# A change to a kernel

A Trainium2 kernel in Tile. Each change is traced through the code before it is run; then its result is given, and at the end why.

## The kernel

This version passes the check below.

~~~python
from contextlib import ExitStack
import concourse.bass as bass
import concourse.tile as tile
from concourse import mybir
from concourse.masks import make_identity
from concourse._compat import with_exitstack
F32 = mybir.dt.float32
F16 = mybir.dt.float16
BF16 = mybir.dt.bfloat16
I32 = mybir.dt.int32
U32 = mybir.dt.uint32
AF = mybir.ActivationFunctionType
ALU = mybir.AluOpType
AX = mybir.AxisListType
P = 128
N_TOK, TOK_D = 32, 300
N_MH, EMB = 20, 64
ROW = EMB + 1
D1, D2, D3 = 1024, 512, 256
PAIR = 2
BLOCK = PAIR * P
ROWS_S = N_MH + 1
GS = 6
GROUPS = 22
GP = GS * ROWS_S
TAIL = P - (GROUPS - 1) * GS
V = {1: 1000, 2: 5000, 3: 10000}
PARTNER = {1: ("oh3", 20), 2: ("oh1", 100), 3: ("oh2", 50)}
NL = {t: -(-(V[t] + PARTNER[t][1]) // P) for t in V}
BATCHES = {3: [2] * 11, 2: [4] * 5 + [2], 1: [8, 8, 6]}
PER_BANK = {3: 1, 2: 2, 1: 8}
G_O4 = TOK_D
G_W = TOK_D + EMB
G_E = G_W + 4
G_COLS = G_E + 6 * EMB
SLOT = {"e1": 0, "e2": 1, "e3": 2, "o1": 3, "o2": 4, "o3": 5}
PLACES = {3: ("e3", "o2"), 2: ("e2", "o1"), 1: ("e1", "o3")}
TOK_GROUP = 4
IDX_TILES = 2
TOKIDX_TILES = 8
def merge(main, side):
    tm = sum(w for w, _ in main) or 1.0
    ts = sum(w for w, _ in side) or 1.0
    i = j = 0
    am = as_ = 0.0
    while i < len(main) or j < len(side):
        if j >= len(side) or (i < len(main) and am / tm <= as_ / ts):
            am += main[i][0]
            main[i][1]()
            i += 1
        else:
            as_ += side[j][0]
            side[j][1]()
            j += 1
@with_exitstack
def kernel_body(
    ctx: ExitStack,
    tc: tile.TileContext,
    idx_tok: bass.AP,
    idx_mh: bass.AP,
    cst: bass.AP,
    off: bass.AP,
    word: bass.AP,
    oh4: bass.AP,
    tab1: bass.AP,
    tab2: bass.AP,
    tab3: bass.AP,
    tabo: bass.AP,
    w1: bass.AP,
    b1: bass.AP,
    w2: bass.AP,
    b2: bass.AP,
    w3: bass.AP,
    b3: bass.AP,
    wd: bass.AP,
    bd: bass.AP,
    out: bass.AP,
):
    nc = tc.nc
    NT = out.shape[0] // P
    M1, M2 = D1 // P, D2 // P
    const = ctx.enter_context(tc.tile_pool(name="const", bufs=1))
    idxp = ctx.enter_context(tc.tile_pool(name="idx", bufs=2))
    tmpp = ctx.enter_context(tc.tile_pool(name="tmp", bufs=1))
    tokp = ctx.enter_context(tc.tile_pool(name="tok", bufs=5))
    gp = ctx.enter_context(tc.tile_pool(name="g", bufs=4))
    hotp = ctx.enter_context(tc.tile_pool(name="hot", bufs=3))
    cntp = ctx.enter_context(tc.tile_pool(name="cnt", bufs=1))
    ps_c = ctx.enter_context(tc.tile_pool(name="ps_c", bufs=3, space=bass.MemoryType.PSUM))
    ps_s = ctx.enter_context(tc.tile_pool(name="ps_s", bufs=2, space=bass.MemoryType.PSUM))
    ps_t = ctx.enter_context(tc.tile_pool(name="ps_t", bufs=1, space=bass.MemoryType.PSUM))
    ps_h = ctx.enter_context(tc.tile_pool(name="ps_h", bufs=2, space=bass.MemoryType.PSUM))
    chunk_rows = [
        [(0, 128)],
        [(128, 256)],
        [(256, 300), (684, 748)],
        [(300, 428)],
        [(428, 556)],
        [(556, 684)],
    ]
    chunk_k = [sum(b - a for a, b in rows) for rows in chunk_rows]
    NK = len(chunk_rows)
    tok_tiles = {}
    def tok_index(i):
        q = i // TOKIDX_TILES
        if q not in tok_tiles:
            n = min(TOKIDX_TILES, NT - q * TOKIDX_TILES)
            it = idxp.tile([P, TOKIDX_TILES, N_TOK + 1], I32, name="it")
            nc.sync.dma_start(
                out=it[:, :n, :], in_=idx_tok[:, q * TOKIDX_TILES : q * TOKIDX_TILES + n, :]
            )
            tok_tiles[q] = it
        return tok_tiles[q][:, i % TOKIDX_TILES, :].bitcast(U32)
    tok_index(0)
    cst_sb = const.tile([P, 5], F32, name="cst_sb")
    nc.sync.dma_start(out=cst_sb, in_=cst)
    off_sb = const.tile([P, IDX_TILES * 3 * GROUPS], I32, name="off_sb")
    nc.sync.dma_start(out=off_sb, in_=off)
    n_iota = NL[3] * GS
    iota_i = tmpp.tile([P, n_iota], I32, name="iota_i")
    nc.gpsimd.iota(iota_i, pattern=[[1, n_iota]], base=0, channel_multiplier=0)
    iota = const.tile([P, n_iota], F16, name="iota")
    nc.vector.tensor_copy(iota, iota_i)
    ident = const.tile([P, P], F32, name="ident")
    make_identity(nc, ident)
    mh_tiles = {}
    def mh_index(i):
        q = i // IDX_TILES
        if q not in mh_tiles:
            shape = [GP, IDX_TILES, 3, GROUPS]
            raw = tmpp.tile(shape, I32, name="raw")
            nc.sync.dma_start(out=raw, in_=idx_mh[:, q * IDX_TILES : (q + 1) * IDX_TILES])
            v = tmpp.tile(shape, I32, name="v")
            n = IDX_TILES * 3 * GROUPS
            nc.vector.tensor_tensor(
                v.rearrange("p a b c -> p (a b c)"),
                raw.rearrange("p a b c -> p (a b c)"),
                off_sb[:GP],
                ALU.add,
            )
            hl = tmpp.tile([GP, 2, n], I32, name="hl")
            vf = v.rearrange("p a b c -> p (a b c)")
            nc.vector.tensor_scalar(hl[:, 0, :], vf, P - 1, None, ALU.bitwise_and)
            nc.vector.tensor_scalar(hl[:, 1, :], vf, 7, None, ALU.logical_shift_right)
            hl16 = idxp.tile([GP, 2, n, 2], F16, name="hl16")
            nc.vector.tensor_copy(hl16[:, 0], hl[:, 0, :].unsqueeze(2).to_broadcast([GP, n, 2]))
            nc.vector.tensor_scalar(
                hl16[:, 1],
                hl[:, 1, :].unsqueeze(2).to_broadcast([GP, n, 2]),
                float(GS),
                cst_sb[:GP, 0:1],
                ALU.mult,
                ALU.add,
            )
            mh_tiles[q] = hl16.rearrange("p k (a b c) e -> p k a b c e", a=IDX_TILES, b=3)
        return mh_tiles[q][:, :, i % IDX_TILES]
    mh_index(0)
    tabs, tabo_sb = {}, const.tile([P, 3, 3, EMB], BF16, name="tabo_sb")
    for t in (3, 2, 1):
        tabs[t] = const.tile([P, NL[t], 3 * ROW], BF16, name=f"tab{t}_sb")
    def split(dst3, src):
        nc.scalar.activation(dst3(0), src, AF.Copy)
        nc.vector.tensor_tensor(src, src, dst3(0), ALU.subtract)
        nc.scalar.activation(dst3(1), src, AF.Copy)
        nc.vector.tensor_tensor(dst3(2), src, dst3(1), ALU.subtract)
    CH = 10
    with tc.tile_pool(name="stage", bufs=4) as stp:
        for t, src in ((3, tab3), (2, tab2), (1, tab1)):
            for c in range(0, NL[t], CH):
                n = min(CH, NL[t] - c)
                st = stp.tile([P, CH, ROW], F32, name="st")
                nc.sync.dma_start(
                    out=st[:, :n, :],
                    in_=src[:, c * ROW : (c + n) * ROW].rearrange("p (c d) -> p c d", d=ROW),
                )
                tb = tabs[t][:, c : c + n, :]
                emb = tb[:, :, 0 : 3 * EMB].rearrange("p c (l d) -> p c l d", d=EMB)
                split(lambda l: emb[:, :, l, :], st[:, :n, 0:EMB])
                split(lambda l: tb[:, :, 3 * EMB + l : 3 * EMB + l + 1], st[:, :n, EMB:ROW])
        st = stp.tile([P, CH, ROW], F32, name="st")
        so = st[:, 0:3, 0:EMB]
        nc.sync.dma_start(out=so, in_=tabo.rearrange("p (t d) -> p t d", d=EMB))
        split(lambda l: tabo_sb[:, :, l, :], so)
    w1_sb = const.tile([P, NK, D1], F32, name="w1_sb")
    for k, rows in enumerate(chunk_rows):
        at = 0
        for a, b in rows:
            nc.sync.dma_start(out=w1_sb[at : at + b - a, k, :], in_=w1[a:b, :])
            at += b - a
    w2_sb = const.tile([P, M1, D2], F32, name="w2_sb")
    nc.sync.dma_start(out=w2_sb, in_=w2.rearrange("(k p) m -> p k m", p=P))
    w3_sb = const.tile([P, M2, D3], F32, name="w3_sb")
    nc.sync.dma_start(out=w3_sb, in_=w3.rearrange("(k p) m -> p k m", p=P))
    wd_sb = const.tile([P, D3], F32, name="wd_sb")
    nc.sync.dma_start(out=wd_sb, in_=wd.to_broadcast([P, D3]))
    b3_sb = const.tile([P, D3], F32, name="b3_sb")
    nc.sync.dma_start(out=b3_sb, in_=b3.to_broadcast([P, D3]))
    b1_sb = const.tile([P, M1], F32, name="b1_sb")
    nc.sync.dma_start(out=b1_sb, in_=b1)
    b2_sb = const.tile([P, M2], F32, name="b2_sb")
    nc.sync.dma_start(out=b2_sb, in_=b2)
    bd_sb = const.tile([P, 1], F32, name="bd_sb")
    nc.sync.dma_start(out=bd_sb, in_=bd.to_broadcast([P, 1]))
    logits = const.tile([P, NT], F32, name="logits")
    hp = ctx.enter_context(tc.tile_pool(name="h", bufs=1))
    gs = {}
    def gather(dst, table, index):
        nc.gpsimd.indirect_dma_start(
            out=dst,
            out_offset=None,
            in_=table,
            in_offset=bass.IndirectOffsetOnAxis(ap=index, axis=0),
        )
    def token_steps(i):
        g = gp.tile([P, G_COLS], F32, name="g")
        gs[i] = g
        it = tok_index(i)
        state = {}
        def group(q):
            def run():
                rows = tokp.tile([P, TOK_GROUP * TOK_D], F32, name="tok_rows")
                for t in range(TOK_GROUP):
                    j = q * TOK_GROUP + t
                    gather(rows[:, t * TOK_D : (t + 1) * TOK_D], word, it[:, j : j + 1])
                if q == 0:
                    state["acc"] = rows
                    gather(g[:, G_O4 : G_O4 + ROW], oh4, it[:, N_TOK : N_TOK + 1])
                    return
                acc = state["acc"]
                nc.vector.tensor_add(acc, acc, rows)
                if q == N_TOK // TOK_GROUP - 1:
                    h = TOK_GROUP * TOK_D // 2
                    nc.vector.tensor_add(acc[:, 0:h], acc[:, 0:h], acc[:, h : 2 * h])
                    nc.vector.tensor_add(g[:, 0:TOK_D], acc[:, 0:TOK_D], acc[:, TOK_D : 2 * TOK_D])
            return run
        return [group(q) for q in range(N_TOK // TOK_GROUP)]
    batches = []
    for i in range(NT):
        for t in (3, 2, 1):
            at = 0
            for n in BATCHES[t]:
                batches.append((i, t, at, n))
                at += n
    built = {}
    LEAD = 2
    build_next = [0]
    def build(k):
        i, t, at, n = batches[k]
        ix = mh_index(i)[:, :, t - 1, at : at + n, :]
        hot = hotp.tile([P, 8 * P], BF16, name="hot_h")
        nc.vector.tensor_tensor(
            hot[:GP, : n * P].rearrange("p (g a e) -> p g a e", g=n, e=2),
            iota[:GP, 0:P]
            .rearrange("p (a e) -> p a e", e=2)
            .unsqueeze(1)
            .to_broadcast([GP, n, P // 2, 2]),
            ix[:, 0].unsqueeze(2).to_broadcast([GP, n, P // 2, 2]),
            ALU.is_equal,
        )
        w = NL[t] * GS
        low = hotp.tile([P, 2 * NL[3] * GS + 12], BF16, name="hot_l")
        nc.vector.tensor_tensor(
            low[:GP, : n * w].rearrange("p (g a e) -> p g a e", g=n, e=2),
            iota[:GP, 0:w]
            .rearrange("p (a e) -> p a e", e=2)
            .unsqueeze(1)
            .to_broadcast([GP, n, w // 2, 2]),
            ix[:, 1].unsqueeze(2).to_broadcast([GP, n, w // 2, 2]),
            ALU.is_equal,
        )
        built[k] = (hot, low)
    counts = {}
    def count_steps(i, t):
        base = i * sum(len(b) for b in BATCHES.values())
        base += {3: 0, 2: len(BATCHES[3]), 1: len(BATCHES[3]) + len(BATCHES[2])}[t]
        w = NL[t] * GS
        cnt = cntp.tile([P, NL[t], P], BF16, name=f"cnt{t}")
        counts[t] = cnt
        steps = []
        for b, n in enumerate(BATCHES[t]):
            k = base + b
            for c in range(0, n, PER_BANK[t]):
                m = min(PER_BANK[t], n - c)
                def run(k=k, c=c, m=m, first=(c == 0)):
                    if first:
                        while build_next[0] <= min(k + LEAD, len(batches) - 1):
                            build(build_next[0])
                            build_next[0] += 1
                    at = batches[k][2]
                    hot, low = built[k]
                    ps = ps_c.tile([P, 512], F32, name="pc")
                    full = 0
                    for x in range(m):
                        lhs = hot[:, (c + x) * P : (c + x + 1) * P]
                        rhs = low[:, (c + x) * w : (c + x + 1) * w]
                        if at + c + x < GROUPS - 1:
                            nc.tensor.matmul(
                                ps[:, x * w : (x + 1) * w], lhs[:GP], rhs[:GP], start=True, stop=True
                            )
                            full += 1
                        else:
                            kk = TAIL * ROWS_S
                            nc.tensor.matmul(
                                ps[:, x * w : x * w + NL[t] * TAIL],
                                lhs[:kk],
                                rhs[:kk].rearrange("p (l s) -> p l s", s=GS)[:, :, 0:TAIL],
                                start=True,
                                stop=True,
                            )
                    s0 = (at + c) * GS
                    if full:
                        nc.scalar.activation(
                            cnt[:, :, s0 : s0 + full * GS].rearrange(
                                "p l (x s) -> p x l s", s=GS
                            ),
                            ps[:, 0 : full * w].rearrange("p (x l s) -> p x l s", x=full, s=GS),
                            AF.Copy,
                        )
                    if full < m:
                        nc.scalar.activation(
                            cnt[:, :, s0 + full * GS : P],
                            ps[:, full * w : full * w + NL[t] * TAIL].rearrange(
                                "p (l s) -> p l s", s=TAIL
                            ),
                            AF.Copy,
                        )
                steps.append((m * max(w / 2.4, 28.0), run))
        return steps
    def table_steps(i, t):
        steps = []
        state = {}
        cnt = counts[t]
        def mm(lo):
            def run():
                if lo == 0:
                    state["acc"] = ps_s.tile([P, 512], F32, name="acc")
                nc.tensor.matmul(
                    state["acc"][:, 0 : 3 * ROW],
                    cnt[:, lo, :],
                    tabs[t][:, lo, :],
                    start=(lo == 0),
                    stop=(lo == NL[t] - 1),
                )
            return run
        def finish():
            acc = state["acc"]
            g = gs[i]
            nc.tensor.matmul(
                acc[:, 3 * ROW : 3 * ROW + 3 * EMB],
                cnt[:, NL[t] - 1, :],
                tabo_sb[:, t - 1].rearrange("p l d -> p (l d)"),
                start=True,
                stop=True,
            )
            a, b = (SLOT[x] for x in PLACES[t])
            blocks = g[:, G_E:G_COLS].rearrange("p (x d) -> p x d", d=EMB)
            nc.vector.tensor_reduce(
                blocks[:, a : b + 1 : b - a, :],
                acc[:, 0 : 6 * ROW]
                .rearrange("p (x e) -> p x e", x=2)[:, :, 0 : 3 * EMB]
                .rearrange("p x (l d) -> p x d l", d=EMB),
                AX.X,
                ALU.add,
            )
            nc.vector.tensor_reduce(
                g[:, G_W + t : G_W + t + 1], acc[:, 3 * EMB : 3 * ROW], AX.X, ALU.add
            )
        for lo in range(NL[t]):
            steps.append((82.0, mm(lo)))
        steps.append((82.0, finish))
        return steps
    def chunk(g, k):
        if k < 2:
            return g[:, k * P : (k + 1) * P]
        if k == 2:
            return g[:, 2 * P : TOK_D + EMB]
        return g[:, G_E + (k - 3) * P : G_E + (k - 2) * P]
    def mlp_steps(j):
        tiles = [gs.pop(j * PAIR + s) for s in range(PAIR)]
        steps = []
        st = {}
        def trans(ks):
            def run():
                if "x" not in st:
                    st["x"] = hp.tile([P, NK, BLOCK], F32, name="x")
                x = st["x"]
                pt = ps_t.tile([P, 512], F32, name="pt")
                for c, k in enumerate(ks):
                    for s, g in enumerate(tiles):
                        at = c * BLOCK + s * P
                        nc.tensor.transpose(pt[: chunk_k[k], at : at + P], chunk(g, k), ident)
                if ks == (0, 1):
                    nc.scalar.activation(
                        x[:, 0:2, :],
                        pt.rearrange("p (k b) -> p k b", k=2),
                        AF.Copy,
                        scale=1.0 / N_TOK,
                    )
                    return
                for c, k in enumerate(ks):
                    scale = {
                        2: cst_sb[: chunk_k[2], 1:2],
                        3: 1.0 / N_MH,
                        4: cst_sb[:, 2:3],
                        5: 1.0,
                    }[k]
                    nc.scalar.activation(
                        x[: chunk_k[k], k, :],
                        pt[: chunk_k[k], c * BLOCK : (c + 1) * BLOCK],
                        AF.Copy,
                        scale=scale,
                    )
            return run
        for ks in ((0, 1), (2, 3), (4, 5)):
            steps.append((4 * 110.0, trans(ks)))
        def layer(src, dst, weights, bias, kks, n_out):
            for m in range(n_out):
                for k, kk in enumerate(kks):
                    def run(m=m, k=k, kk=kk):
                        if dst not in st:
                            st[dst] = hp.tile([P, n_out, BLOCK], F32, name=dst)
                        if k == 0:
                            st["ph"] = ps_h.tile([P, BLOCK], F32, name="ph")
                        nc.tensor.matmul(
                            st["ph"],
                            weights[:kk, k, m * P : (m + 1) * P],
                            st[src][:kk, k, :],
                            start=(k == 0),
                            stop=(k == len(kks) - 1),
                        )
                        if k == len(kks) - 1:
                            nc.scalar.activation(
                                st[dst][:, m, :], st["ph"], AF.Relu, bias=bias[:, m : m + 1]
                            )
                    steps.append((440.0, run))
        layer("x", "h1", w1_sb, b1_sb, chunk_k, M1)
        layer("h1", "h2", w2_sb, b2_sb, [P] * M1, M2)
        for s in range(PAIR):
            for k in range(M2):
                def run(s=s, k=k):
                    if k == 0:
                        st["ph"] = ps_h.tile([P, D3], F32, name="ph")
                    nc.tensor.matmul(
                        st["ph"],
                        st["h2"][:, k, s * P : (s + 1) * P],
                        w3_sb[:, k, :],
                        start=(k == 0),
                        stop=(k == M2 - 1),
                    )
                    if k == M2 - 1:
                        h3 = hp.tile([P, D3], F32, name="h3")
                        nc.vector.tensor_add(h3, st["ph"], b3_sb)
                        t3 = hp.tile([P, D3], F32, name="t3")
                        dot = hp.tile([P, 1], F32, name="dot")
                        nc.vector.scalar_tensor_tensor(
                            t3, h3, 0.0, wd_sb, ALU.max, ALU.mult
                        )
                        nc.vector.tensor_reduce(dot, t3, AX.X, ALU.add)
                        wide = hp.tile([P, 1], F32, name="wide")
                        nc.vector.tensor_reduce(
                            wide, tiles[s][:, G_W : G_W + 4], AX.X, ALU.add
                        )
                        c = j * PAIR + s
                        nc.vector.tensor_add(logits[:, c : c + 1], dot, wide)
                steps.append((440.0, run))
        return steps
    def cut(steps, n):
        total = sum(w for w, _ in steps)
        parts, acc = [[] for _ in range(n)], 0.0
        for w, f in steps:
            parts[min(int(acc / total * n), n - 1)].append((w, f))
            acc += w
        return parts
    backlog = []
    def phase(main, side, tok):
        mlp = backlog.pop(0) if backlog else []
        seq = []
        merge(
            [(w, lambda w=w, f=f: seq.append((w, f))) for w, f in main],
            [(w, lambda w=w, f=f: seq.append((w, f))) for w, f in side],
        )
        seq2 = []
        merge(
            [(w, lambda w=w, f=f: seq2.append((w, f))) for w, f in seq],
            [(w, lambda w=w, f=f: seq2.append((w, f))) for w, f in mlp],
        )
        merge(seq2, [(1.0, f) for f in tok])
    for i in range(NT + 1):
        side = []
        if i > 0:
            side = table_steps(i - 1, 2) + table_steps(i - 1, 1)
        if i < NT:
            tok = token_steps(i)
            phase(count_steps(i, 3), side, tok[:4])
        else:
            phase([], side, [])
        if i > 0 and i % PAIR == 0:
            backlog.extend(cut(mlp_steps(i // PAIR - 1), 2 * PAIR))
        if i < NT:
            main = count_steps(i, 2) + count_steps(i, 1)
            phase(main, table_steps(i, 3), tok[4:])
    while backlog:
        phase([], [], [])
    po = ps_t.tile([P, 512], F32, name="pt")
    nc.tensor.transpose(po[:NT, 0:P], logits, ident)
    y = hp.tile([NT, P], F32, name="y")
    nc.scalar.activation(y, po[:NT, 0:P], AF.Sigmoid, bias=bd_sb[:NT, :])
    nc.sync.dma_start(out=out.rearrange("(t p) o -> t (p o)", p=P), in_=y)
def kernel(**inputs):
    import numpy as np
    import concourse.bacc as bacc
    from concourse.bass_utils import run_bass_kernel_spmd
    a = {k: np.asarray(v) for k, v in inputs.items()}
    def w(name):
        return a["L0_rec_" + name]
    batch = a["r_token_idx"].shape[0]
    nt = batch // P
    laid = {}
    tok = np.concatenate([a["r_token_idx"], a["r_oh4_idx"][:, None]], axis=1)
    laid["idx_tok"] = tok.reshape(nt, P, N_TOK + 1).transpose(1, 0, 2)
    groups = []
    for t in (1, 2, 3):
        x = np.concatenate([a[f"r_mh{t}_idx"], a[f"r_{PARTNER[t][0]}_idx"][:, None]], axis=1)
        x = x.reshape(nt, P, ROWS_S)
        x = np.concatenate([x, np.zeros((nt, GROUPS * GS - P, ROWS_S), x.dtype)], axis=1)
        groups.append(x.reshape(nt, GROUPS, GP))
    laid["idx_mh"] = np.stack(groups, axis=1).transpose(3, 0, 1, 2)
    p = np.arange(P)
    cst = np.zeros((P, 5), np.float32)
    cst[:, 0] = p // ROWS_S
    cst[:, 1] = np.where(p < TOK_D - 2 * P, 1.0 / N_TOK, 1.0)
    cst[:, 2] = np.where(p < EMB, 1.0 / N_MH, 1.0)
    laid["cst"] = cst
    off = np.stack([np.where(p % ROWS_S == N_MH, V[t], 0) for t in (1, 2, 3)], axis=1)
    off = np.broadcast_to(off[:, None, :, None], (P, IDX_TILES, 3, GROUPS))
    laid["off"] = off.reshape(P, -1).astype(np.int32)
    laid["word_emb"] = w("word_emb")
    laid["oh4"] = np.concatenate([w("emb_oh4"), w("wide_oh4")], axis=1)
    ohs = []
    for t in (1, 2, 3):
        name, n = PARTNER[t]
        x = np.zeros((NL[t] * P, ROW), np.float32)
        x[: V[t], :EMB] = w(f"emb_mh{t}")
        x[: V[t], EMB:] = w(f"wide_mh{t}")
        x[V[t] : V[t] + n, EMB:] = w(f"wide_{name}")
        laid[f"tab{t}"] = x.reshape(NL[t], P, ROW).transpose(1, 0, 2).reshape(P, NL[t] * ROW)
        o = np.zeros((P, EMB), np.float32)
        at = V[t] % P
        o[at : at + n] = w(f"emb_{name}")
        ohs.append(o)
    laid["tabo"] = np.concatenate(ohs, axis=1)
    laid["W1"], laid["b1"] = w("W1"), w("b1").reshape(-1, P).T
    laid["W2"], laid["b2"] = w("W2"), w("b2").reshape(-1, P).T
    laid["W3"], laid["b3"] = w("W3"), w("b3").reshape(1, -1)
    laid["Wd"] = w("Wd").reshape(1, -1)
    laid["bd"] = w("bd").reshape(1, 1)
    nc = bacc.Bacc("TRN2", target_bir_lowering=False, num_devices=1)
    arrays, args = {}, []
    for name, x in laid.items():
        x = np.ascontiguousarray(x)
        arrays[f"in_{name}_dram"] = x
        args.append(
            nc.dram_tensor(
                f"in_{name}_dram", x.shape, mybir.dt.from_np(x.dtype), kind="ExternalInput"
            ).ap()
        )
    args.append(nc.dram_tensor("out_0_dram", (batch, 1), F32, kind="ExternalOutput").ap())
    with tile.TileContext(nc) as tc:
        kernel_body(tc, *args)
    r = run_bass_kernel_spmd(nc, [arrays], core_ids=[0])
    return r.results[0]["out_0_dram"]
~~~

## The check

Each version is built for the chip and then run in the instruction-level simulator with its race detector on. The run must end, and the outputs must be finite and agree with the reference within bounds. A version can fail by a data race, a semaphore race, a deadlock, NaN or inf, wrong values, a read of memory that it has not written, or a refusal by the build. The simulator fills memory that was never written with NaN and refuses most reads of bytes that still belong to an earlier tile. Tile gives a tile its slot at its first write; tiles of one tag take their slots in the order in which the code first writes them, while other ready work may be reordered; a deadlock over slots is found when the kernel is built.

## Change 1, to the kernel above

~~~diff
--- before.py
+++ after.py
@@ -78,6 +78,18 @@
 ):
     nc = tc.nc
     NT = out.shape[0] // P
+    issued = {}
+    def keep(ins):
+        prev = issued.get(ins.ins.engine)
+        if prev is not None:
+            tc.add_manual_dep(
+                ins.ins,
+                prev.name,
+                mybir.DependencyInfo(mybir.DependencyClass.NoSync, mybir.DependencyReason.DATA),
+                reason="issue order",
+            )
+        issued[ins.ins.engine] = ins.ins
+        return ins
     M1, M2 = D1 // P, D2 // P
     const = ctx.enter_context(tc.tile_pool(name="const", bufs=1))
     idxp = ctx.enter_context(tc.tile_pool(name="idx", bufs=2))
@@ -120,7 +132,7 @@
     iota_i = tmpp.tile([P, n_iota], I32, name="iota_i")
     nc.gpsimd.iota(iota_i, pattern=[[1, n_iota]], base=0, channel_multiplier=0)
     iota = const.tile([P, n_iota], F16, name="iota")
-    nc.vector.tensor_copy(iota, iota_i)
+    keep(nc.vector.tensor_copy(iota, iota_i))
     ident = const.tile([P, P], F32, name="ident")
     make_identity(nc, ident)
     mh_tiles = {}
@@ -132,26 +144,26 @@
             nc.sync.dma_start(out=raw, in_=idx_mh[:, q * IDX_TILES : (q + 1) * IDX_TILES])
             v = tmpp.tile(shape, I32, name="v")
             n = IDX_TILES * 3 * GROUPS
-            nc.vector.tensor_tensor(
+            keep(nc.vector.tensor_tensor(
                 v.rearrange("p a b c -> p (a b c)"),
                 raw.rearrange("p a b c -> p (a b c)"),
                 off_sb[:GP],
                 ALU.add,
-            )
+            ))
             hl = tmpp.tile([GP, 2, n], I32, name="hl")
             vf = v.rearrange("p a b c -> p (a b c)")
-            nc.vector.tensor_scalar(hl[:, 0, :], vf, P - 1, None, ALU.bitwise_and)
-            nc.vector.tensor_scalar(hl[:, 1, :], vf, 7, None, ALU.logical_shift_right)
+            keep(nc.vector.tensor_scalar(hl[:, 0, :], vf, P - 1, None, ALU.bitwise_and))
+            keep(nc.vector.tensor_scalar(hl[:, 1, :], vf, 7, None, ALU.logical_shift_right))
             hl16 = idxp.tile([GP, 2, n, 2], F16, name="hl16")
-            nc.vector.tensor_copy(hl16[:, 0], hl[:, 0, :].unsqueeze(2).to_broadcast([GP, n, 2]))
-            nc.vector.tensor_scalar(
+            keep(nc.vector.tensor_copy(hl16[:, 0], hl[:, 0, :].unsqueeze(2).to_broadcast([GP, n, 2])))
+            keep(nc.vector.tensor_scalar(
                 hl16[:, 1],
                 hl[:, 1, :].unsqueeze(2).to_broadcast([GP, n, 2]),
                 float(GS),
                 cst_sb[:GP, 0:1],
                 ALU.mult,
                 ALU.add,
-            )
+            ))
             mh_tiles[q] = hl16.rearrange("p k (a b c) e -> p k a b c e", a=IDX_TILES, b=3)
         return mh_tiles[q][:, :, i % IDX_TILES]
     mh_index(0)
@@ -159,10 +171,10 @@
     for t in (3, 2, 1):
         tabs[t] = const.tile([P, NL[t], 3 * ROW], BF16, name=f"tab{t}_sb")
     def split(dst3, src):
-        nc.scalar.activation(dst3(0), src, AF.Copy)
-        nc.vector.tensor_tensor(src, src, dst3(0), ALU.subtract)
-        nc.scalar.activation(dst3(1), src, AF.Copy)
-        nc.vector.tensor_tensor(dst3(2), src, dst3(1), ALU.subtract)
+        keep(nc.scalar.activation(dst3(0), src, AF.Copy))
+        keep(nc.vector.tensor_tensor(src, src, dst3(0), ALU.subtract))
+        keep(nc.scalar.activation(dst3(1), src, AF.Copy))
+        keep(nc.vector.tensor_tensor(dst3(2), src, dst3(1), ALU.subtract))
     CH = 10
     with tc.tile_pool(name="stage", bufs=4) as stp:
         for t, src in ((3, tab3), (2, tab2), (1, tab1)):
@@ -205,12 +217,12 @@
     hp = ctx.enter_context(tc.tile_pool(name="h", bufs=1))
     gs = {}
     def gather(dst, table, index):
-        nc.gpsimd.indirect_dma_start(
+        keep(nc.gpsimd.indirect_dma_start(
             out=dst,
             out_offset=None,
             in_=table,
             in_offset=bass.IndirectOffsetOnAxis(ap=index, axis=0),
-        )
+        ))
     def token_steps(i):
         g = gp.tile([P, G_COLS], F32, name="g")
         gs[i] = g
@@ -227,11 +239,11 @@
                     gather(g[:, G_O4 : G_O4 + ROW], oh4, it[:, N_TOK : N_TOK + 1])
                     return
                 acc = state["acc"]
-                nc.vector.tensor_add(acc, acc, rows)
+                keep(nc.vector.tensor_add(acc, acc, rows))
                 if q == N_TOK // TOK_GROUP - 1:
                     h = TOK_GROUP * TOK_D // 2
-                    nc.vector.tensor_add(acc[:, 0:h], acc[:, 0:h], acc[:, h : 2 * h])
-                    nc.vector.tensor_add(g[:, 0:TOK_D], acc[:, 0:TOK_D], acc[:, TOK_D : 2 * TOK_D])
+                    keep(nc.vector.tensor_add(acc[:, 0:h], acc[:, 0:h], acc[:, h : 2 * h]))
+                    keep(nc.vector.tensor_add(g[:, 0:TOK_D], acc[:, 0:TOK_D], acc[:, TOK_D : 2 * TOK_D]))
             return run
         return [group(q) for q in range(N_TOK // TOK_GROUP)]
     batches = []
@@ -248,7 +260,7 @@
         i, t, at, n = batches[k]
         ix = mh_index(i)[:, :, t - 1, at : at + n, :]
         hot = hotp.tile([P, 8 * P], BF16, name="hot_h")
-        nc.vector.tensor_tensor(
+        keep(nc.vector.tensor_tensor(
             hot[:GP, : n * P].rearrange("p (g a e) -> p g a e", g=n, e=2),
             iota[:GP, 0:P]
             .rearrange("p (a e) -> p a e", e=2)
@@ -256,10 +268,10 @@
             .to_broadcast([GP, n, P // 2, 2]),
             ix[:, 0].unsqueeze(2).to_broadcast([GP, n, P // 2, 2]),
             ALU.is_equal,
-        )
+        ))
         w = NL[t] * GS
         low = hotp.tile([P, 2 * NL[3] * GS + 12], BF16, name="hot_l")
-        nc.vector.tensor_tensor(
+        keep(nc.vector.tensor_tensor(
             low[:GP, : n * w].rearrange("p (g a e) -> p g a e", g=n, e=2),
             iota[:GP, 0:w]
             .rearrange("p (a e) -> p a e", e=2)
@@ -267,7 +279,7 @@
             .to_broadcast([GP, n, w // 2, 2]),
             ix[:, 1].unsqueeze(2).to_broadcast([GP, n, w // 2, 2]),
             ALU.is_equal,
-        )
+        ))
         built[k] = (hot, low)
     counts = {}
     def count_steps(i, t):
@@ -294,36 +306,36 @@
                         lhs = hot[:, (c + x) * P : (c + x + 1) * P]
                         rhs = low[:, (c + x) * w : (c + x + 1) * w]
                         if at + c + x < GROUPS - 1:
-                            nc.tensor.matmul(
+                            keep(nc.tensor.matmul(
                                 ps[:, x * w : (x + 1) * w], lhs[:GP], rhs[:GP], start=True, stop=True
-                            )
+                            ))
                             full += 1
                         else:
                             kk = TAIL * ROWS_S
-                            nc.tensor.matmul(
+                            keep(nc.tensor.matmul(
                                 ps[:, x * w : x * w + NL[t] * TAIL],
                                 lhs[:kk],
                                 rhs[:kk].rearrange("p (l s) -> p l s", s=GS)[:, :, 0:TAIL],
                                 start=True,
                                 stop=True,
-                            )
+                            ))
                     s0 = (at + c) * GS
                     if full:
-                        nc.scalar.activation(
+                        keep(nc.scalar.activation(
                             cnt[:, :, s0 : s0 + full * GS].rearrange(
                                 "p l (x s) -> p x l s", s=GS
                             ),
                             ps[:, 0 : full * w].rearrange("p (x l s) -> p x l s", x=full, s=GS),
                             AF.Copy,
-                        )
+                        ))
                     if full < m:
-                        nc.scalar.activation(
+                        keep(nc.scalar.activation(
                             cnt[:, :, s0 + full * GS : P],
                             ps[:, full * w : full * w + NL[t] * TAIL].rearrange(
                                 "p (l s) -> p l s", s=TAIL
                             ),
                             AF.Copy,
-                        )
+                        ))
                 steps.append((m * max(w / 2.4, 28.0), run))
         return steps
     def table_steps(i, t):
@@ -334,37 +346,37 @@
             def run():
                 if lo == 0:
                     state["acc"] = ps_s.tile([P, 512], F32, name="acc")
-                nc.tensor.matmul(
+                keep(nc.tensor.matmul(
                     state["acc"][:, 0 : 3 * ROW],
                     cnt[:, lo, :],
                     tabs[t][:, lo, :],
                     start=(lo == 0),
                     stop=(lo == NL[t] - 1),
-                )
+                ))
             return run
         def finish():
             acc = state["acc"]
             g = gs[i]
-            nc.tensor.matmul(
+            keep(nc.tensor.matmul(
                 acc[:, 3 * ROW : 3 * ROW + 3 * EMB],
                 cnt[:, NL[t] - 1, :],
                 tabo_sb[:, t - 1].rearrange("p l d -> p (l d)"),
                 start=True,
                 stop=True,
-            )
+            ))
             a, b = (SLOT[x] for x in PLACES[t])
             blocks = g[:, G_E:G_COLS].rearrange("p (x d) -> p x d", d=EMB)
-            nc.vector.tensor_reduce(
+            keep(nc.vector.tensor_reduce(
                 blocks[:, a : b + 1 : b - a, :],
                 acc[:, 0 : 6 * ROW]
                 .rearrange("p (x e) -> p x e", x=2)[:, :, 0 : 3 * EMB]
                 .rearrange("p x (l d) -> p x d l", d=EMB),
                 AX.X,
                 ALU.add,
-            )
-            nc.vector.tensor_reduce(
+            ))
+            keep(nc.vector.tensor_reduce(
                 g[:, G_W + t : G_W + t + 1], acc[:, 3 * EMB : 3 * ROW], AX.X, ALU.add
-            )
+            ))
         for lo in range(NL[t]):
             steps.append((82.0, mm(lo)))
         steps.append((82.0, finish))
@@ -388,14 +400,14 @@
                 for c, k in enumerate(ks):
                     for s, g in enumerate(tiles):
                         at = c * BLOCK + s * P
-                        nc.tensor.transpose(pt[: chunk_k[k], at : at + P], chunk(g, k), ident)
+                        keep(nc.tensor.transpose(pt[: chunk_k[k], at : at + P], chunk(g, k), ident))
                 if ks == (0, 1):
-                    nc.scalar.activation(
+                    keep(nc.scalar.activation(
                         x[:, 0:2, :],
                         pt.rearrange("p (k b) -> p k b", k=2),
                         AF.Copy,
                         scale=1.0 / N_TOK,
-                    )
+                    ))
                     return
                 for c, k in enumerate(ks):
                     scale = {
@@ -404,12 +416,12 @@
                         4: cst_sb[:, 2:3],
                         5: 1.0,
                     }[k]
-                    nc.scalar.activation(
+                    keep(nc.scalar.activation(
                         x[: chunk_k[k], k, :],
                         pt[: chunk_k[k], c * BLOCK : (c + 1) * BLOCK],
                         AF.Copy,
                         scale=scale,
-                    )
+                    ))
             return run
         for ks in ((0, 1), (2, 3), (4, 5)):
             steps.append((4 * 110.0, trans(ks)))
@@ -421,17 +433,17 @@
                             st[dst] = hp.tile([P, n_out, BLOCK], F32, name=dst)
                         if k == 0:
                             st["ph"] = ps_h.tile([P, BLOCK], F32, name="ph")
-                        nc.tensor.matmul(
+                        keep(nc.tensor.matmul(
                             st["ph"],
                             weights[:kk, k, m * P : (m + 1) * P],
                             st[src][:kk, k, :],
                             start=(k == 0),
                             stop=(k == len(kks) - 1),
-                        )
+                        ))
                         if k == len(kks) - 1:
-                            nc.scalar.activation(
+                            keep(nc.scalar.activation(
                                 st[dst][:, m, :], st["ph"], AF.Relu, bias=bias[:, m : m + 1]
-                            )
+                            ))
                     steps.append((440.0, run))
         layer("x", "h1", w1_sb, b1_sb, chunk_k, M1)
         layer("h1", "h2", w2_sb, b2_sb, [P] * M1, M2)
@@ -440,28 +452,28 @@
                 def run(s=s, k=k):
                     if k == 0:
                         st["ph"] = ps_h.tile([P, D3], F32, name="ph")
-                    nc.tensor.matmul(
+                    keep(nc.tensor.matmul(
                         st["ph"],
                         st["h2"][:, k, s * P : (s + 1) * P],
                         w3_sb[:, k, :],
                         start=(k == 0),
                         stop=(k == M2 - 1),
-                    )
+                    ))
                     if k == M2 - 1:
                         h3 = hp.tile([P, D3], F32, name="h3")
-                        nc.vector.tensor_add(h3, st["ph"], b3_sb)
+                        keep(nc.vector.tensor_add(h3, st["ph"], b3_sb))
                         t3 = hp.tile([P, D3], F32, name="t3")
                         dot = hp.tile([P, 1], F32, name="dot")
-                        nc.vector.scalar_tensor_tensor(
+                        keep(nc.vector.scalar_tensor_tensor(
                             t3, h3, 0.0, wd_sb, ALU.max, ALU.mult
-                        )
-                        nc.vector.tensor_reduce(dot, t3, AX.X, ALU.add)
+                        ))
+                        keep(nc.vector.tensor_reduce(dot, t3, AX.X, ALU.add))
                         wide = hp.tile([P, 1], F32, name="wide")
-                        nc.vector.tensor_reduce(
+                        keep(nc.vector.tensor_reduce(
                             wide, tiles[s][:, G_W : G_W + 4], AX.X, ALU.add
-                        )
+                        ))
                         c = j * PAIR + s
-                        nc.vector.tensor_add(logits[:, c : c + 1], dot, wide)
+                        keep(nc.vector.tensor_add(logits[:, c : c + 1], dot, wide))
                 steps.append((440.0, run))
         return steps
     def cut(steps, n):
@@ -502,9 +514,9 @@
     while backlog:
         phase([], [], [])
     po = ps_t.tile([P, 512], F32, name="pt")
-    nc.tensor.transpose(po[:NT, 0:P], logits, ident)
+    keep(nc.tensor.transpose(po[:NT, 0:P], logits, ident))
     y = hp.tile([NT, P], F32, name="y")
-    nc.scalar.activation(y, po[:NT, 0:P], AF.Sigmoid, bias=bd_sb[:NT, :])
+    keep(nc.scalar.activation(y, po[:NT, 0:P], AF.Sigmoid, bias=bd_sb[:NT, :]))
     nc.sync.dma_start(out=out.rearrange("(t p) o -> t (p o)", p=P), in_=y)
 def kernel(**inputs):
     import numpy as np
~~~

### Trace

1. Hunks in order.
 - `issued` and `keep` are new. For each engine, an instruction passed to `keep` gets a NoSync edge to the previous kept one.
 - iota copy, `mh_index`, `split`: vector and scalar instructions are wrapped (tags iota, v, hl, hl16, st, tabs).
 - `gather`: Pool indirect DMAs are wrapped (tags tok_rows, g).
 - `token_steps`, `build`: vector adds and compares are wrapped (tok_rows, g, hot_h, hot_l).
 - `count_steps`, `table_steps`: matmuls, activations and reduces are wrapped (pc, acc, cnt1 to cnt3, g).
 - `mlp_steps`: transposes, matmuls, activations and vector tail are wrapped (pt, x, h1, h2, ph, h3, t3, dot, wide, logits).
 - Final transpose and sigmoid are wrapped.
 No shape, index, pool size or operand changes.

2. Does the helper make the intended edge? `tc.add_manual_dep(ins.ins, prev.name, ...)` passes the later instruction first and the earlier one's name second. The edge therefore runs from later to earlier. It adds no semaphore increment, so data waits stay as Tile derives them. The effect is that kept instructions on one engine are issued in the order in which the Python emits them. What each builder call returns is not printed; `.ins` is taken as it is used.

3. The new risk follows from that. Previously, ready work could pass a stalled instruction. Now it cannot. For each tag, when the code emits the first write of tile n + bufs, has it already emitted the last access of tile n? If not, can that last access be stuck behind the waiting write?

4. hot_h and hot_l, bufs=3, `LEAD = 2`. First trip, k=0: builds 0, 1, 2 fill three slots. At k=1, build 3 needs slot 0, and batch 0's matmuls were emitted in earlier main steps. At a middle k, build k+2 needs the slot of k-1, whose matmuls came before. At the end, `len(batches) - 1` caps the loop. Main order survives every `merge`, so this tag closes.

5. pc has three slots, and each tile is written and read inside one `run`. acc has two slots, and each runs from `lo == 0` to `finish` in a sequential side list. cnt3 of i is written in phase iA and read in phase iB by `table_steps(i, 3)`, before phase (i+1)A. cnt2 and cnt1 are written in iB and read in (i+1)A, before (i+1)B. All of these fit program order with bufs=1.

6. x, h1, h2, bufs=1: pair j+1's part 0 is queued after pair j's part 3 has been run by `backlog.pop(0)`, so the last reads come first. h3, t3, dot and wide live in one step. ph and pt likewise follow one another. hl16, bufs=2: the third tile (i=4) needs q=0, whose builds for i=0 and 1 are long emitted. st, bufs=4: each load's splits precede the load four tiles later. No cycle here.

7. tok_rows, bufs=5: q=0's rows stay as `acc` until q=7, and each other rows tile is released by the add in its own step. Five slots cover one held tile and four moving ones. By itself this is sound.

8. g, bufs=4. The tile is requested in `token_steps(i)`, but its first write is in group q=0: `gather(g[:, G_O4 : G_O4 + ROW], oh4, ...)` on Pool. g0 to g3 take the four slots, so g4 needs g0 released. The last read of g0 is `wide, tiles[s][:, G_W : G_W + 4]` at s=0, k=3, on the vector engine.

9. When is that read emitted? `mlp_steps(0)` joins the backlog after phase 2A, as `cut(..., 4)`. It has 3 transpose steps, 8·6=48, 4·8=32 and 2·4=8: 91 steps of weight 440. `int(acc / total * 4)` gives indices 0–22, 23–45, 46–68, 69–90. The parts are consumed in phases 2B, 3A, 3B and 4A. Index 86 holds the s=0 reduce, so it is the 18th of 22 steps in phase 4A.

10. Where is g4's first write? Phase 4A also receives `tok[:4]` of i=4. In `merge(seq2, ...)`, one seq2 step goes first, then token group 0, because am/tm is then above 0. Group 1 follows once about 25% of seq2's weight is out, group 2 at about 50%, group 3 at about 75%. The s=0 reduce is reached only when am/tm of the main list passes 17/22, about 77% of seq2. So groups 1 and 2 are certainly emitted before it.

11. Pool order in 4A: four row gathers of group 0, the oh4 gather into g4, four row gathers of group 1. The oh4 gather cannot get a slot until g0 is released. Under `keep`, group 1's gathers must issue after it.

12. Vector order in 4A: group 1's `keep(nc.vector.tensor_add(acc, acc, rows))`, later group 2's add, later the s=0 `wide` reduce. The add reads rows that group 1's gathers write.

13. Does the loop close? The g4 gather waits for the release of g0. That waits for the `wide` reduce. The reduce is held behind group 1's add. The add needs group 1's gathers. Those are held behind the g4 gather. Every link is either data, slot or a new edge, so it is a cycle on every schedule. Before the change the reduce could pass the add, since it needs only g0 and its own slot for `wide`; group 1's gathers could also pass the g4 gather.

14. Does the trip exist? It needs NT of at least 5. `NT = out.shape[0] // P`, and the batch size is not printed. `TOKIDX_TILES = 8` with a two-slot index pool and the `min(TOKIDX_TILES, NT - ...)` tail are sized for more than four tiles. With NT=4 there would be no fifth g and no cycle.

15. Remaining places: the final transpose and sigmoid follow every logits write in code order. Setup splits alternate scalar and vector in their data order, so the edges agree with the data. No value, PSUM access or memory bound is altered, hence no race or wrong number is in prospect.

16. Weighing: the only fault found is the cycle over the g slot at i=4, between Pool's order and the vector engine's order. It would show when the kernel is built and the scheduler finds no issuable instruction. The forecast is deadlock, with the unprinted batch size as the main doubt.

Verdict before the run: it deadlocks (chance of passing: 9 in 100).

### Result

The version deadlocked.

~~~text
DeadlockException: Deadlock detected!
Tile it_9022 (needed by I-9023, InstDMACopy from kernel.py::121) is waiting for a slot of tag 'it' (without tag= or offset=, a tile's tag is its name) of pool 'idx' (bufs=2); all of that tag's slots are held by it_4528, it_88.
Tile g_2281 (needed by I-2305, InstDMACopy from kernel.py::220) is waiting for a slot of tag 'g' (without tag= or offset=, a tile's tag is its name) of pool 'g' (bufs=4); all of that tag's slots are held by g_1203, g_1731, g_283, g_714.
Tile raw_4472 (needed by I-4473, InstDMACopy from kernel.py::144) is waiting for a slot of tag 'raw' (without tag= or offset=, a tile's tag is its name) of pool 'tmp' (bufs=1); all of that tag's slots are held by raw_3349.
If the tiles on a line above must be live at the same time, raise bufs= for their tag or give some of them another tag.
  line 580, in kernel: with tile.TileContext(nc) as tc:
~~~

## Trying a fix

Step 13 found this cycle. `g_2281` is the fifth `g` tile, and the four holders include `g_283`, tile 0; I-2305 is the `oh4` gather. `it_9022`, a third `it` tile, settles step 14: NT exceeds 16. The repair must postpone the first write of `g`.

~~~diff
--- before.py
+++ after.py
@@ -237,9 +237,9 @@
                 if q == 0:
                     state["acc"] = rows
-                    gather(g[:, G_O4 : G_O4 + ROW], oh4, it[:, N_TOK : N_TOK + 1])
                     return
                 acc = state["acc"]
                 keep(nc.vector.tensor_add(acc, acc, rows))
                 if q == N_TOK // TOK_GROUP - 1:
+                    gather(g[:, G_O4 : G_O4 + ROW], oh4, it[:, N_TOK : N_TOK + 1])
                     h = TOK_GROUP * TOK_D // 2
                     keep(nc.vector.tensor_add(acc[:, 0:h], acc[:, 0:h], acc[:, h : 2 * h]))
~~~

The `oh4` gather moves to q=7, in `tok[4:]`. Every write of g4 then falls in phase 4B, after all reads of g0 and g1 were emitted in 4A; later pairs repeat this. The first read of g in `mlp_steps` still follows the gather. No pool grows. `it` and `raw` look like consequences. The doubt left is how a NoSync edge combines with a data edge between the same two instructions. Chance of passing: 85 in 100.

The patched version passed the check.

The run confirms that the cycle over `g` is gone and no second fault shows; the patched version was not run on a chip. The patch cures the fault and leaves every `keep` call in place, giving up the early start of the `oh4` gather.

"Every write of g4 then falls in phase 4B" is false: `finish` for tables 2 and 1 writes it in 5A. "must postpone" is too strong: moving the `wide` reduce beside the first transposes, with a `wide` slot for each tile of the pair, would also free g0 (not run).

## Why change 1 failed

The rule is in the code and the message: a new tile's first write must not be ordered before the use that frees its slot. `keep` set that order through two engines, since the freeing read was pinned behind an add whose gathers were pinned behind that write. Without `keep`, the reduce could go ahead of the add.

On a chip. The build stops while the instructions are being ordered, so no program exists and nothing reaches a chip.

The trace in hindsight. The forecast was right. Step 13 decided it, resting on the counts of steps 8 to 12, which hold. The patched version bears this out: with the first write of `g` moved to phase B, the build completes.

Step 14 left NT open, and the message settles it. Step 6 did not examine `it` or `raw`; both appear in the message, and as their lines were left alone and the patched version passed, they were consequences. The trace named no second fault, and none showed.

To carry over. When program order is pinned on one or more engines, check for each tag with more tiles than slots that the last use freeing a slot is emitted before the first write that needs it, or at least that no chain of pinned order, data dependences, slot waits (of other tags too) and the order of first writes within a tag puts that use behind that write.
